# A change to a kernel

A Trainium2 kernel in Tile. Each change is traced through the code before it is run; then its result is given, and at the end why.

## The inputs

From the reference program:

~~~python
kernel_name = 'mk_xattn_ffn_d1_seqx_r4_3b9cda'
~~~

The reference program's inputs, by name, type and shape:

~~~text
x: float32 [8, 256, 512]
ctx_2048: float32 [8, 256, 512]
mask_Bx1x2048_fk1: float32 [8, 1, 512]
L0_xattn_Wq: float32 [256, 256]
L0_xattn_bq: float32 [256]
L0_xattn_Wk: float32 [256, 256]
L0_xattn_bk: float32 [256]
L0_xattn_Wv: float32 [256, 256]
L0_xattn_bv: float32 [256]
L0_ffn_router_w: float32 [8, 512]
L0_ffn_shared_gate: float32 [352, 512]
L0_ffn_shared_up: float32 [352, 512]
L0_ffn_shared_down: float32 [512, 352]
L0_ffn_w_gate: float32 [8, 352, 512]
L0_ffn_w_up: float32 [8, 352, 512]
L0_ffn_w_down: float32 [8, 512, 352]
~~~

## The kernel

This version passes the check below.

~~~python
from collections import deque
from contextlib import ExitStack
import concourse.bass as bass
import concourse.tile as tile
from concourse import mybir
from concourse.masks import make_identity
from concourse._compat import with_exitstack
F32 = mybir.dt.float32
BF16 = mybir.dt.bfloat16
AF = mybir.ActivationFunctionType
ALU = mybir.AluOpType
AX = mybir.AxisListType
PSUM = bass.MemoryType.PSUM
P = 128
B, C, T = 8, 256, 512
HEADS, HD = 16, 16
E, I = 8, 352
NKC = T // P
ICH = [(0, 128), (128, 128), (256, 96)]
BIG = 1.0e6
EPS = 1e-5
NG = 4
NSTEP = 4
@with_exitstack
def xattn_ffn_kernel(
    ctx: ExitStack,
    tc: tile.TileContext,
    x: bass.AP,
    src: bass.AP,
    mask: bass.AP,
    Wq: bass.AP,
    bq: bass.AP,
    Wk: bass.AP,
    bk: bass.AP,
    Wv: bass.AP,
    bv: bass.AP,
    router_w: bass.AP,
    shared_gate: bass.AP,
    shared_up: bass.AP,
    shared_down: bass.AP,
    w_gate: bass.AP,
    w_up: bass.AP,
    w_down: bass.AP,
    out: bass.AP,
):
    nc = tc.nc
    def pool(name, bufs, **kw):
        return ctx.enter_context(tc.tile_pool(name=name, bufs=bufs, **kw))
    const = pool("const", 1)
    wts = pool("wts", 1)
    one = pool("one", 1)
    two = pool("two", 2)
    three = pool("three", 3)
    four = pool("four", 4)
    ps_s = pool("ps_s", 2, space=PSUM)
    ps_av = pool("ps_av", 1, space=PSUM)
    ps_m = pool("ps_m", 3, space=PSUM)
    turn = [0]
    def evacuate(dst, ps):
        turn[0] ^= 1
        if turn[0]:
            nc.vector.tensor_copy(dst, ps)
        else:
            nc.scalar.copy(dst, ps)
    ident = const.tile([P, P], F32, name="ident")
    make_identity(nc, ident)
    negid = const.tile([P, P], F32, name="negid")
    nc.vector.tensor_scalar(negid, ident, -1.0, None, ALU.mult)
    rowis = const.tile([P, 32], F32, name="rowis")
    nc.vector.tensor_reduce(rowis, ident.rearrange("p (j r) -> p r j", j=4), AX.X, ALU.add)
    R16, R17, R18 = (rowis[:, r : r + 1] for r in (16, 17, 18))
    colq = const.tile([P, NG], F32, name="colq")
    colk = const.tile([P, NG], F32, name="colk")
    ck = const.tile([P, 1], F32, name="ck")
    ak = const.tile([P, 1], F32, name="ak")
    cq = const.tile([P, 1], F32, name="cq")
    aq = const.tile([P, 1], F32, name="aq")
    nc.vector.memset(colq, 0.0)
    nc.vector.memset(colk, 0.0)
    for col, bias in ((colq, bq), (colk, bk)):
        by_head = bias.rearrange("(g j d) -> j d g", j=4, d=HD)
        for j in range(4):
            nc.sync.dma_start(out=col[32 * j : 32 * j + HD, :], in_=by_head[j])
    nc.vector.tensor_scalar(cq, R16, -1.0, None, ALU.mult)
    nc.vector.tensor_sub(aq, R16, R17)
    nc.vector.tensor_scalar(aq, aq, BIG, None, ALU.mult)
    nc.vector.tensor_add(ck, R16, R17)
    nc.vector.tensor_add(ck, ck, R18)
    nc.vector.tensor_add(ak, ck, R17)
    nc.vector.tensor_scalar(ak, ak, -1.0, 1.0, ALU.mult, ALU.add)
    nc.vector.tensor_scalar(colq, colq, 0.25, aq, ALU.mult, ALU.add)
    nc.vector.tensor_scalar(colk, colk, ck, None, ALU.add)
    sel = const.tile([P, 4, 32], F32, name="sel")
    pack = const.tile([P, 4, HD], F32, name="pack")
    ident_j = ident.rearrange("p (j r) -> p j r", j=4)
    for odd in range(2):
        r = HD * (1 - odd)
        nc.vector.tensor_copy(sel[:, odd::2, :], ident_j[:, odd::2, r : r + 1].to_broadcast([P, 2, 32]))
        nc.vector.tensor_copy(pack[:, odd::2, :], ident_j[:, odd::2, HD * odd : HD * odd + HD])
    sel = sel.rearrange("p j r -> p (j r)")
    pack = pack.rearrange("p j d -> p (j d)")
    mhalf = const.tile([P, 2], F32, name="mhalf")
    nc.gpsimd.memset(mhalf, -0.5)
    rank = const.tile([P, E], F32, name="rank")
    for e in range(E):
        nc.gpsimd.memset(rank[:, e : e + 1], float(E - e))
    bvb = const.tile([P, C], F32, name="bvb")
    nc.sync.dma_start(out=bvb, in_=bv.partition_broadcast(P))
    NM = []
    for i in range(2):
        nm = const.tile([P, NSTEP, P], F32, name=f"nm{i}")
        nc.gpsimd.memset(nm, 0.0)
        NM.append(nm)
    WqT = wts.tile([P, 2, NG, 4, 32], F32, name="WqT")
    WkT = wts.tile([P, 2, NG, 4, 32], F32, name="WkT")
    WvT = wts.tile([P, 2, C], F32, name="WvT")
    nc.gpsimd.memset(WqT, 0.0)
    nc.gpsimd.memset(WkT, 0.0)
    def load_square(W):
        nat = four.tile([P, 2, C], F32, tag="acc", name="wnat")
        nc.sync.dma_start(out=nat, in_=W.rearrange("(o p) c -> p o c", p=P))
        pt = ps_m.tile([P, 2, 2, P], F32, tag="mm", name="pt")
        for kc in range(2):
            for oh in range(2):
                nc.tensor.transpose(pt[:, kc, oh, :], nat[:, oh, kc * P : (kc + 1) * P], ident)
        return pt.rearrange("p k o c -> p k (o c)")
    pt = load_square(Wq)
    for kc in range(2):
        nc.scalar.mul(
            WqT[:, kc, :, :, 0:HD].rearrange("p g j d -> p (g j) d"),
            pt[:, kc, :].rearrange("p (h d) -> p h d", d=HD),
            0.25,
        )
    pt = load_square(Wk)
    for kc in range(2):
        nc.vector.tensor_copy(
            WkT[:, kc, :, :, 0:HD].rearrange("p g j d -> p (g j) d"),
            pt[:, kc, :].rearrange("p (h d) -> p h d", d=HD),
        )
    pt = load_square(Wv)
    nc.scalar.copy(WvT, pt)
    mnat = one.tile([B * 4, P], F32, name="mnat")
    nc.sync.dma_start(out=mnat, in_=mask.rearrange("b o (c p) -> (b o c) p", p=P))
    mcol = const.tile([P, B * 4], F32, name="mcol")
    pt = ps_m.tile([P, B * 4], F32, tag="mm", name="pt")
    nc.tensor.transpose(pt, mnat, ident[: B * 4, : B * 4])
    nc.vector.tensor_copy(mcol, pt)
    guT = wts.tile([P, E, 2, NKC, I], BF16, name="guT")
    dT = wts.tile([P, E, 3, T], BF16, name="dT")
    sguT = wts.tile([P, 2, NKC, I], F32, name="sguT")
    sdT = wts.tile([P, 3, T], F32, name="sdT")
    rT = wts.tile([P, NKC, E], F32, name="rT")
    def load_router():
        nat = four.tile([E, T], F32, tag="acc", name="wnat")
        nc.sync.dma_start(out=nat, in_=router_w)
        pt = ps_m.tile([P, NKC, E], F32, tag="mm", name="pt")
        for kc in range(NKC):
            nc.tensor.transpose(pt[:, kc, :], nat[:, kc * P : (kc + 1) * P], ident[:E, :E])
        nc.vector.tensor_copy(rT, pt)
    def weight_thunks():
        def up_rows(W, dst, ic):
            i0, n = ICH[ic]
            nat = four.tile([P, T], F32, tag="acc", name="wnat")
            nc.sync.dma_start(out=nat[:n, :], in_=W[i0 : i0 + n, :])
            def go():
                pt = ps_m.tile([P, NKC, P], F32, tag="mm", name="pt")
                for kc in range(NKC):
                    nc.tensor.transpose(pt[:, kc, :n], nat[:n, kc * P : (kc + 1) * P], ident[:n, :n])
                evacuate(dst[:, :, i0 : i0 + n], pt[:, :, :n])
            return go
        def down_rows(W, dst, hc):
            nat = four.tile([P, I], F32, tag="acc", name="wnat")
            nc.sync.dma_start(out=nat, in_=W[hc * P : (hc + 1) * P, :])
            def go():
                pt = ps_m.tile([P, 3, P], F32, tag="mm", name="pt")
                for ic, (i0, n) in enumerate(ICH):
                    nc.tensor.transpose(pt[:n, ic, :], nat[:, i0 : i0 + n], ident)
                cols = slice(hc * P, (hc + 1) * P)
                evacuate(dst[:, 0:2, cols], pt[:, 0:2, :])
                evacuate(dst[: ICH[2][1], 2, cols], pt[: ICH[2][1], 2, :])
            return go
        def of(gate, up, down, gu, d):
            for m, W in ((0, gate), (1, up)):
                for ic in range(3):
                    yield lambda W=W, m=m, ic=ic: up_rows(W, gu[:, m], ic)
            for hc in range(NKC):
                yield lambda hc=hc: down_rows(down, d, hc)
        todo = list(of(shared_gate, shared_up, shared_down, sguT, sdT))
        for e in range(E):
            todo += of(w_gate[e], w_up[e], w_down[e], guT[:, e], dT[:, e])
        ahead = deque()
        def one_more():
            while todo and len(ahead) < 2:
                ahead.append(todo.pop(0)())
            ahead.popleft()()
        return [load_router] + [one_more] * len(todo)
    def norm_stats(rows, n, tag):
        mv = two.tile([P, n, 2], F32, tag=f"mv{tag}", name="mv")
        for i in range(n):
            st = two.tile([P, 6], F32, tag=f"st{tag}", name="st")
            nc.vector.bn_stats(st, rows[i])
            nc.vector.bn_aggr(mv[:, i, :], st)
        ve = two.tile([P, n], F32, tag=f"ve{tag}", name="ve")
        nc.vector.tensor_scalar(ve, mv[:, :, 1], EPS, None, ALU.add)
        rs = two.tile([P, n], F32, tag=f"rs{tag}", name="rs")
        nc.gpsimd.tensor_tensor(rs, ve, mhalf[:, :n], ALU.pow)
        return mv, rs
    S = {}
    def load_batch(b):
        xt = two.tile([P, 2, T], F32, tag="x", name=f"x{b}")
        nc.sync.dma_start(out=xt, in_=x[b].rearrange("(h p) t -> p h t", p=P))
        mb = two.tile([P, T], F32, tag="mb", name=f"mb{b}")
        nc.sync.dma_start(out=mb, in_=mask[b, 0].partition_broadcast(P))
        ct = one.tile([P, 2, T], F32, tag="ctx", name=f"ctx{b}")
        nc.sync.dma_start(out=ct, in_=src[b].rearrange("(h p) t -> p h t", p=P))
        S[b] = {"x": xt, "mb": mb, "ctx": ct}
    def start_batch(b):
        s = S[b]
        xt, mb, ct = s["x"], s["mb"], s["ctx"]
        mbq = one.tile([P, T], F32, tag="mbq", name=f"mbq{b}")
        mbk = one.tile([P, T], F32, tag="mbk", name=f"mbk{b}")
        nc.vector.tensor_scalar(mbq, mb, cq, None, ALU.add)
        nc.vector.tensor_scalar(mbk, mb, ak, ck, ALU.mult, ALU.add)
        mv, rs = norm_stats([xt[:, i, :] for i in range(2)], 2, "a")
        xm = one.tile([P, 2, T], F32, tag="xm", name=f"xm{b}")
        for i in range(2):
            nc.gpsimd.tensor_mul(ct[:, i, :], ct[:, i, :], mb)
            nc.vector.tensor_scalar(
                xm[:, i, :], xt[:, i, :], mv[:, i, 0:1], rs[:, i : i + 1], ALU.subtract, ALU.mult
            )
            nc.gpsimd.tensor_mul(xm[:, i, :], xm[:, i, :], mb)
        s.update(mbq=mbq, mbk=mbk, xm=xm)
    def project_v(b):
        V = two.tile([P, 4, HEADS // 2, 3, HD], F32, tag="V", name=f"V{b}")
        nc.gpsimd.memset(V[:, :, :, 1, :].rearrange("p s h d -> p (s h) d"), 1.0)
        ct = S[b]["ctx"]
        by_pair = lambda t: t.rearrange("p (h o d) -> p o h d", o=2, d=HD)
        for sc in range(4):
            ps = ps_m.tile([P, C], F32, tag="mm", name="psv")
            for kc in range(2):
                nc.tensor.matmul(
                    ps, ct[:, kc, sc * P : (sc + 1) * P], WvT[:, kc, :], start=(kc == 0), stop=(kc == 1)
                )
            for odd in range(2):
                nc.vector.scalar_tensor_tensor(
                    V[:, sc, :, 2 * odd, :],
                    by_pair(bvb)[:, odd], mcol[:, b * 4 + sc : b * 4 + sc + 1], by_pair(ps)[:, odd],
                    ALU.mult, ALU.add,
                )
        S[b]["V"] = V
    QK = {}
    def project_qk(G):
        b, g = divmod(G, NG)
        s = S[b]
        got = []
        for nm, W, rhs, mbx, col in (
            ("q", WqT, s["xm"], s["mbq"], colq),
            ("k", WkT, s["ctx"], s["mbk"], colk),
        ):
            ps = ps_m.tile([P, T], F32, tag="mm", name="ps" + nm)
            for kc in range(2):
                nc.tensor.matmul(
                    ps, W[:, kc, g].rearrange("p j r -> p (j r)"), rhs[:, kc, :], start=(kc == 0), stop=(kc == 1)
                )
            t = three.tile([P, T], F32, tag=nm, name=f"{nm}{G}")
            nc.vector.scalar_tensor_tensor(t, mbx, col[:, g : g + 1], ps, ALU.mult, ALU.add)
            got.append(t)
        QK[G] = tuple(got)
    def row_max(G, tci, half):
        q, k = QK[G]
        ps = ps_s.tile([P, 2, T], F32, tag="s", name="s1")
        for jj in range(2):
            r = slice(32 * (2 * half + jj), 32 * (2 * half + jj) + 32)
            nc.tensor.matmul(ps[:, jj, :], q[r, tci * P : (tci + 1) * P], k[r, :], start=True, stop=True)
        c0 = 64 * half + 18
        nc.vector.reduce_max(NM[G % 2][:, tci, c0 : c0 + 33 : 32], ps, axis=AX.X)
    def take_max(G):
        q, _ = QK[G]
        ps = ps_m.tile([P, T], F32, tag="mm", name="psn")
        for tci in range(NSTEP):
            nc.tensor.matmul(ps[:, tci * P : (tci + 1) * P], NM[G % 2][:, tci, :], negid, start=True, stop=True)
        nc.vector.tensor_add(q, q, ps)
    ET = {}
    def exp_scores(G, sc, half):
        q, k = QK[G]
        if (G, sc) not in ET:
            ET[G, sc] = {}
        ps = ps_s.tile([P, 2, T], F32, tag="s", name="s2")
        for jj in range(2):
            r = slice(32 * (2 * half + jj), 32 * (2 * half + jj) + 32)
            nc.tensor.matmul(ps[:, jj, :], k[r, sc * P : (sc + 1) * P], q[r, :], start=True, stop=True)
        e = three.tile([P, 2, T], F32, tag="e", name="e")
        nc.scalar.activation(e, ps, AF.Exp)
        ET[G, sc][half] = e
    AVT = {}
    def attend(G, sc):
        b, g = divmod(G, NG)
        V = S[b]["V"]
        if sc == 0:
            AVT[G] = ps_av.tile([P, T], F32, tag="av", name="av")
        et = ET.pop((G, sc))
        for j in (2, 3, 0, 1):
            nc.tensor.matmul(
                AVT[G][32 * j : 32 * j + 32, :],
                V[:, sc, 2 * g + j // 2, j % 2 : j % 2 + 2, :].rearrange("p o d -> p (o d)"),
                et[j // 2][:, j % 2, :],
                start=(sc == 0),
                stop=(sc == NSTEP - 1),
            )
    UT = {}
    def divide(G):
        b = G // NG
        u = two.tile([P, T], F32, tag="u", name=f"u{G}")
        nc.scalar.copy(u, AVT.pop(G))
        ps = ps_m.tile([P, T], F32, tag="mm", name="psd")
        nc.tensor.matmul(ps, sel, u, start=True, stop=True)
        rd = one.tile([P, T], F32, tag="rd", name="rd")
        nc.vector.reciprocal(rd, ps)
        nc.gpsimd.tensor_mul(rd, rd, S[b]["mb"])
        nc.gpsimd.tensor_mul(u, u, rd)
        UT[G] = u
    def residual(b, tt):
        s = S[b]
        ps = ps_m.tile([P, T], F32, tag="mm", name="psx")
        for i in range(2):
            nc.tensor.matmul(
                ps[64 * i : 64 * i + 64, :], pack, UT.pop(4 * b + 2 * tt + i), start=True, stop=True
            )
        acc = four.tile([P, T], F32, tag="acc", name=f"acc{b}_{tt}")
        nc.vector.tensor_add(acc, s["x"][:, tt, :], ps)
        mv, rs = norm_stats([acc], 1, "f")
        xn = one.tile([P, T], F32, tag="xn", name="xn")
        nc.vector.tensor_scalar(xn, acc, mv[:, 0, 0:1], rs[:, 0:1], ALU.subtract, ALU.mult)
        nc.gpsimd.tensor_add(acc, acc, xn)
        s["acc", tt] = acc
        s["xn", tt] = xn
    def turn_tokens(b, tt):
        s = S[b]
        xn = s.pop(("xn", tt))
        if tt == 0:
            s["xT"] = two.tile([P, NKC, C], F32, tag="xT", name=f"xT{b}")
            s["xTb"] = two.tile([P, NKC, C], BF16, tag="xTb", name=f"xTb{b}")
        ps = ps_m.tile([P, NKC, P], F32, tag="mm", name="pst")
        for kc in range(NKC):
            nc.tensor.transpose(ps[:, kc, :], xn[:, kc * P : (kc + 1) * P], ident)
        cols = slice(tt * P, (tt + 1) * P)
        nc.scalar.copy(s["xT"][:, :, cols], ps)
        nc.gpsimd.tensor_copy(s["xTb"][:, :, cols], s["xT"][:, :, cols])
    def route(b):
        xT = S[b]["xT"]
        sm = lambda nm, n=E: two.tile([P, 2, n], F32, tag="r_" + nm, name=nm)
        wide = lambda t: t.to_broadcast([P, 2, E])
        ps = ps_m.tile([P, 2, E], F32, tag="mm", name="psr")
        for tt in range(2):
            for kc in range(NKC):
                nc.tensor.matmul(
                    ps[:, tt, :], xT[:, kc, tt * P : (tt + 1) * P], rT[:, kc, :],
                    start=(kc == 0), stop=(kc == NKC - 1),
                )
        w = sm("w")
        nc.vector.tensor_copy(w, ps)
        m = sm("m", 1)
        nc.vector.reduce_max(m[:, :, 0], w, axis=AX.X)
        nc.vector.tensor_sub(w, w, wide(m))
        nc.scalar.activation(w, w, AF.Exp)
        nc.vector.reduce_sum(m[:, :, 0], w, axis=AX.X)
        nc.vector.reciprocal(m, m)
        nc.vector.tensor_mul(w, w, wide(m))
        left = w
        hits = []
        rank2 = rank.rearrange("p (o e) -> p o e", o=1).to_broadcast([P, 2, E])
        for i in range(2):
            best = sm("best", 1)
            hit = sm(f"hit{i}")
            nc.vector.reduce_max(best[:, :, 0], left, axis=AX.X)
            nc.vector.tensor_tensor(hit, left, wide(best), ALU.is_equal)
            nc.vector.tensor_mul(hit, hit, rank2)
            first = sm("first", 1)
            nc.vector.reduce_max(first[:, :, 0], hit, axis=AX.X)
            nc.vector.tensor_tensor(hit, hit, wide(first), ALU.is_equal)
            hits.append(hit)
            if i == 0:
                left = sm("left")
                nc.vector.scalar_tensor_tensor(left, hit, -2.0, w, ALU.mult, ALU.add)
        nc.vector.tensor_add(hits[0], hits[0], hits[1])
        comb16 = two.tile([P, 2, E], BF16, tag="r_comb16", name="comb16")
        nc.vector.tensor_mul(comb16, w, hits[0])
        comb = sm("comb")
        nc.vector.tensor_scalar(comb, comb16, 0.5, None, ALU.mult)
        S[b]["comb"] = comb
    def gate_up(b, gu, xT, dt, tag):
        h = two.tile([P, 3, C], dt, tag="h" + tag, name="h", bufs=1 if dt == F32 else 2)
        def product(ps, m, ic):
            i0, n = ICH[ic]
            for kc in range(NKC):
                nc.tensor.matmul(
                    ps, gu[:, m, kc, i0 : i0 + n], xT[:, kc, :], start=(kc == 0), stop=(kc == NKC - 1)
                )
        pg = ps_m.tile([P, 2, C], F32, tag="mm", name="pg")
        pu = ps_m.tile([P, 2, C], F32, tag="mm", name="pu")
        for m, ps in ((0, pg), (1, pu)):
            for ic in range(2):
                product(ps[:, ic, :], m, ic)
        th = two.tile([P, 2, C], F32, tag="th", name="th")
        nc.scalar.activation(th, pg, AF.Tanh, scale=0.5)
        nc.vector.scalar_tensor_tensor(h[:, 0:2, :], th, 1.0, pu, ALU.add, ALU.mult)
        n = ICH[2][1]
        pgu = ps_m.tile([P, 2, C], F32, tag="mm", name="pgu")
        for m in range(2):
            product(pgu[:n, m, :], m, 2)
        th = two.tile([P, C], F32, tag="th", name="th")
        nc.scalar.activation(th[:n, :], pgu[:n, 0, :], AF.Tanh, scale=0.5)
        nc.vector.scalar_tensor_tensor(h[:n, 2, :], th[:n, :], 1.0, pgu[:n, 1, :], ALU.add, ALU.mult)
        return h
    def down(b, h, d, e):
        s = S[b]
        for tt in range(2):
            ps = ps_m.tile([P, T], F32, tag="mm", name="psy")
            for ic, (i0, n) in enumerate(ICH):
                nc.tensor.matmul(
                    ps, h[:n, ic, tt * P : (tt + 1) * P], d[:n, ic, :], start=(ic == 0), stop=(ic == 2)
                )
            acc = s["acc", tt]
            scale = 0.5 if e is None else s["comb"][:, tt, e : e + 1]
            nc.vector.scalar_tensor_tensor(acc, ps, scale, acc, ALU.mult, ALU.add)
    def ffn_thunks(b):
        hs = {}
        def gu_of(e):
            s = S[b]
            if e is None:
                hs[e] = gate_up(b, sguT, s["xT"], F32, "s")
            else:
                hs[e] = gate_up(b, guT[:, e], s["xTb"], BF16, "")
        def down_of(e):
            down(b, hs.pop(e), sdT if e is None else dT[:, e], e)
        def store():
            for tt in range(2):
                nc.sync.dma_start(out=out[b, tt * P : (tt + 1) * P, :], in_=S[b]["acc", tt])
            del S[b]
        units = [None] + list(range(E))
        todo = [lambda: gu_of(None), lambda: route(b)]
        for before, e in zip(units, units[1:]):
            todo += [lambda e=e: gu_of(e), lambda e=before: down_of(e)]
        return todo + [lambda: down_of(units[-1]), store]
    last = B * NG
    queue = deque()
    def fill(steps):
        n = -(-len(queue) // max(steps, 1))
        for _ in range(n):
            queue.popleft()()
    load_batch(0)
    start_batch(0)
    project_qk(0)
    project_qk(1)
    project_v(0)
    for st in range(NSTEP):
        for half in range(2):
            row_max(0, st, half)
    take_max(0)
    queue.extend(weight_thunks())
    steps_left = NG * NSTEP
    for G in range(last + 1):
        b, g = divmod(G, NG)
        for st in range(NSTEP):
            if G < last:
                for half in range(2):
                    if G + 1 < last:
                        row_max(G + 1, st, half)
                    exp_scores(G, st, 1 - half)
            if st > 0 and G < last:
                attend(G, st - 1)
            if G > 0:
                pb, pg = divmod(G - 1, NG)
                if st == 0:
                    attend(G - 1, NSTEP - 1)
                    divide(G - 1)
                elif st == 1 and pg % 2 == 1:
                    residual(pb, pg // 2)
                elif st == 2 and pg % 2 == 1:
                    turn_tokens(pb, pg // 2)
                elif st == 3 and pg == 3:
                    assert not queue
                    queue.extend(ffn_thunks(pb))
                    steps_left = NG * NSTEP
            if G < last:
                if g == 1 and st == 0 and b + 1 < B:
                    load_batch(b + 1)
                if g == 2 and st == 0 and b + 1 < B:
                    start_batch(b + 1)
                if g == 3 and st == 1 and b + 1 < B:
                    project_v(b + 1)
                if st == 2 and G + 2 < last:
                    project_qk(G + 2)
                if st == 3 and G + 1 < last:
                    take_max(G + 1)
            fill(steps_left)
            steps_left -= 1
    while queue:
        queue.popleft()()
_INS = [
    "x", "ctx_2048", "mask_Bx1x2048_fk1",
    "L0_xattn_Wq", "L0_xattn_bq", "L0_xattn_Wk", "L0_xattn_bk", "L0_xattn_Wv", "L0_xattn_bv",
    "L0_ffn_router_w", "L0_ffn_shared_gate", "L0_ffn_shared_up", "L0_ffn_shared_down",
    "L0_ffn_w_gate", "L0_ffn_w_up", "L0_ffn_w_down",
]
_OUTS = [((B, C, T), "float32")]
def kernel(**inputs):
    import numpy as _np
    import concourse.bacc as _bacc
    import concourse.tile as _tile
    from concourse import mybir as _mybir
    from concourse.bass_utils import run_bass_kernel_spmd as _run
    nc = _bacc.Bacc("TRN2", target_bir_lowering=False, num_devices=1)
    arrays, args = {}, []
    for name in _INS:
        a = _np.ascontiguousarray(inputs[name])
        arrays[f"in_{name}_dram"] = a
        args.append(nc.dram_tensor(f"in_{name}_dram", a.shape, _mybir.dt.from_np(a.dtype), kind="ExternalInput").ap())
    for i, (shape, dtype) in enumerate(_OUTS):
        dt = _mybir.dt.from_np(_np.dtype(dtype))
        args.append(nc.dram_tensor(f"out_{i}_dram", shape, dt, kind="ExternalOutput").ap())
    with _tile.TileContext(nc) as tc:
        xattn_ffn_kernel(tc, *args)
    r = _run(nc, [arrays], core_ids=[0])
    got = tuple(r.results[0][f"out_{i}_dram"] for i in range(len(_OUTS)))
    return got[0]
~~~

## The check

Each version is built for the chip and then run in the instruction-level simulator with its race detector on. The run must end, and the outputs must be finite and agree with the reference within bounds. A version can fail by a data race, a semaphore race, a deadlock, NaN or inf, wrong values, a read of memory that it has not written, or a refusal by the build. The simulator fills memory that was never written with NaN and refuses most reads of bytes that still belong to an earlier tile. Tile gives a tile its slot at its first write; tiles of one tag take their slots in the order in which the code first writes them, while other ready work may be reordered; a deadlock over slots is found when the kernel is built.

## Change 1, to the kernel above

~~~diff
--- before.py
+++ after.py
@@ -44,6 +44,7 @@
     out: bass.AP,
 ):
     nc = tc.nc
+    ctx.enter_context(tc.manual_schedule())
     def pool(name, bufs, **kw):
         return ctx.enter_context(tc.tile_pool(name=name, bufs=bufs, **kw))
     const = pool("const", 1)
@@ -51,7 +52,7 @@
     one = pool("one", 1)
     two = pool("two", 2)
     three = pool("three", 3)
-    four = pool("four", 4)
+    seven = pool("seven", 7)
     ps_s = pool("ps_s", 2, space=PSUM)
     ps_av = pool("ps_av", 1, space=PSUM)
     ps_m = pool("ps_m", 3, space=PSUM)
@@ -117,7 +118,7 @@
     nc.gpsimd.memset(WqT, 0.0)
     nc.gpsimd.memset(WkT, 0.0)
     def load_square(W):
-        nat = four.tile([P, 2, C], F32, tag="acc", name="wnat")
+        nat = seven.tile([P, 2, C], F32, tag="acc", name="wnat")
         nc.sync.dma_start(out=nat, in_=W.rearrange("(o p) c -> p o c", p=P))
         pt = ps_m.tile([P, 2, 2, P], F32, tag="mm", name="pt")
         for kc in range(2):
@@ -151,7 +152,7 @@
     sdT = wts.tile([P, 3, T], F32, name="sdT")
     rT = wts.tile([P, NKC, E], F32, name="rT")
     def load_router():
-        nat = four.tile([E, T], F32, tag="acc", name="wnat")
+        nat = seven.tile([E, T], F32, tag="acc", name="wnat")
         nc.sync.dma_start(out=nat, in_=router_w)
         pt = ps_m.tile([P, NKC, E], F32, tag="mm", name="pt")
         for kc in range(NKC):
@@ -160,7 +161,7 @@
     def weight_thunks():
         def up_rows(W, dst, ic):
             i0, n = ICH[ic]
-            nat = four.tile([P, T], F32, tag="acc", name="wnat")
+            nat = seven.tile([P, T], F32, tag="acc", name="wnat")
             nc.sync.dma_start(out=nat[:n, :], in_=W[i0 : i0 + n, :])
             def go():
                 pt = ps_m.tile([P, NKC, P], F32, tag="mm", name="pt")
@@ -169,7 +170,7 @@
                 evacuate(dst[:, :, i0 : i0 + n], pt[:, :, :n])
             return go
         def down_rows(W, dst, hc):
-            nat = four.tile([P, I], F32, tag="acc", name="wnat")
+            nat = seven.tile([P, I], F32, tag="acc", name="wnat")
             nc.sync.dma_start(out=nat, in_=W[hc * P : (hc + 1) * P, :])
             def go():
                 pt = ps_m.tile([P, 3, P], F32, tag="mm", name="pt")
@@ -185,15 +186,18 @@
                     yield lambda W=W, m=m, ic=ic: up_rows(W, gu[:, m], ic)
             for hc in range(NKC):
                 yield lambda hc=hc: down_rows(down, d, hc)
-        todo = list(of(shared_gate, shared_up, shared_down, sguT, sdT))
-        for e in range(E):
-            todo += of(w_gate[e], w_up[e], w_down[e], guT[:, e], dT[:, e])
+        todo = []
+        for ex in [None] + list(range(E)):
+            if ex is None:
+                todo += of(shared_gate, shared_up, shared_down, sguT, sdT)
+            else:
+                todo += of(w_gate[ex], w_up[ex], w_down[ex], guT[:, ex], dT[:, ex])
         ahead = deque()
         def one_more():
-            while todo and len(ahead) < 2:
+            while todo and len(ahead) < 3:
                 ahead.append(todo.pop(0)())
             ahead.popleft()()
-        return [load_router] + [one_more] * len(todo)
+        return [(0.5, one_more)] * len(todo)
     def norm_stats(rows, n, tag):
         mv = two.tile([P, n, 2], F32, tag=f"mv{tag}", name="mv")
         for i in range(n):
@@ -230,12 +234,15 @@
             )
             nc.gpsimd.tensor_mul(xm[:, i, :], xm[:, i, :], mb)
         s.update(mbq=mbq, mbk=mbk, xm=xm)
-    def project_v(b):
-        V = two.tile([P, 4, HEADS // 2, 3, HD], F32, tag="V", name=f"V{b}")
-        nc.gpsimd.memset(V[:, :, :, 1, :].rearrange("p s h d -> p (s h) d"), 1.0)
+    def project_v(b, only=None):
+        if only in (None, 0):
+            V = two.tile([P, 4, HEADS // 2, 3, HD], F32, tag="V", name=f"V{b}")
+            nc.gpsimd.memset(V[:, :, :, 1, :].rearrange("p s h d -> p (s h) d"), 1.0)
+            S[b]["V"] = V
+        V = S[b]["V"]
         ct = S[b]["ctx"]
         by_pair = lambda t: t.rearrange("p (h o d) -> p o h d", o=2, d=HD)
-        for sc in range(4):
+        for sc in range(4) if only is None else [only]:
             ps = ps_m.tile([P, C], F32, tag="mm", name="psv")
             for kc in range(2):
                 nc.tensor.matmul(
@@ -247,16 +254,17 @@
                     by_pair(bvb)[:, odd], mcol[:, b * 4 + sc : b * 4 + sc + 1], by_pair(ps)[:, odd],
                     ALU.mult, ALU.add,
                 )
-        S[b]["V"] = V
     QK = {}
-    def project_qk(G):
+    def project_qk(G, side=None):
         b, g = divmod(G, NG)
         s = S[b]
-        got = []
-        for nm, W, rhs, mbx, col in (
+        got = QK.setdefault(G, [])
+        for i, (nm, W, rhs, mbx, col) in enumerate((
             ("q", WqT, s["xm"], s["mbq"], colq),
             ("k", WkT, s["ctx"], s["mbk"], colk),
-        ):
+        )):
+            if side not in (None, i):
+                continue
             ps = ps_m.tile([P, T], F32, tag="mm", name="ps" + nm)
             for kc in range(2):
                 nc.tensor.matmul(
@@ -265,7 +273,6 @@
             t = three.tile([P, T], F32, tag=nm, name=f"{nm}{G}")
             nc.vector.scalar_tensor_tensor(t, mbx, col[:, g : g + 1], ps, ALU.mult, ALU.add)
             got.append(t)
-        QK[G] = tuple(got)
     def row_max(G, tci, half):
         q, k = QK[G]
         ps = ps_s.tile([P, 2, T], F32, tag="s", name="s1")
@@ -308,17 +315,19 @@
                 stop=(sc == NSTEP - 1),
             )
     UT = {}
+    def divide_copy(G):
+        u = two.tile([P, T], F32, tag="u", name=f"u{G}")
+        nc.scalar.copy(u, AVT.pop(G))
+        UT[G] = u
     def divide(G):
         b = G // NG
-        u = two.tile([P, T], F32, tag="u", name=f"u{G}")
-        nc.scalar.copy(u, AVT.pop(G))
+        u = UT[G]
         ps = ps_m.tile([P, T], F32, tag="mm", name="psd")
         nc.tensor.matmul(ps, sel, u, start=True, stop=True)
         rd = one.tile([P, T], F32, tag="rd", name="rd")
         nc.vector.reciprocal(rd, ps)
         nc.gpsimd.tensor_mul(rd, rd, S[b]["mb"])
         nc.gpsimd.tensor_mul(u, u, rd)
-        UT[G] = u
     def residual(b, tt):
         s = S[b]
         ps = ps_m.tile([P, T], F32, tag="mm", name="psx")
@@ -326,10 +335,10 @@
             nc.tensor.matmul(
                 ps[64 * i : 64 * i + 64, :], pack, UT.pop(4 * b + 2 * tt + i), start=True, stop=True
             )
-        acc = four.tile([P, T], F32, tag="acc", name=f"acc{b}_{tt}")
+        acc = seven.tile([P, T], F32, tag="acc", name=f"acc{b}_{tt}")
         nc.vector.tensor_add(acc, s["x"][:, tt, :], ps)
         mv, rs = norm_stats([acc], 1, "f")
-        xn = one.tile([P, T], F32, tag="xn", name="xn")
+        xn = one.tile([P, T], F32, tag="rd", name="xn")
         nc.vector.tensor_scalar(xn, acc, mv[:, 0, 0:1], rs[:, 0:1], ALU.subtract, ALU.mult)
         nc.gpsimd.tensor_add(acc, acc, xn)
         s["acc", tt] = acc
@@ -388,115 +397,172 @@
         comb = sm("comb")
         nc.vector.tensor_scalar(comb, comb16, 0.5, None, ALU.mult)
         S[b]["comb"] = comb
-    def gate_up(b, gu, xT, dt, tag):
-        h = two.tile([P, 3, C], dt, tag="h" + tag, name="h", bufs=1 if dt == F32 else 2)
+    def gate_up(get, gu, dt, tag, hs, e):
+        t = {}
+        unit = 0.44 if dt == BF16 else 1.72
         def product(ps, m, ic):
             i0, n = ICH[ic]
+            xT = get()
             for kc in range(NKC):
                 nc.tensor.matmul(
                     ps, gu[:, m, kc, i0 : i0 + n], xT[:, kc, :], start=(kc == 0), stop=(kc == NKC - 1)
                 )
-        pg = ps_m.tile([P, 2, C], F32, tag="mm", name="pg")
-        pu = ps_m.tile([P, 2, C], F32, tag="mm", name="pu")
-        for m, ps in ((0, pg), (1, pu)):
-            for ic in range(2):
-                product(ps[:, ic, :], m, ic)
-        th = two.tile([P, 2, C], F32, tag="th", name="th")
-        nc.scalar.activation(th, pg, AF.Tanh, scale=0.5)
-        nc.vector.scalar_tensor_tensor(h[:, 0:2, :], th, 1.0, pu, ALU.add, ALU.mult)
+        def whole(m):
+            t[m] = ps_m.tile([P, 2, C], F32, tag="mm", name="pg" if m == 0 else "pu")
+        def gate():
+            th = two.tile([P, 2, C], F32, tag="th", name="th")
+            nc.scalar.activation(th, t[0], AF.Tanh, scale=0.5)
+            t["th"] = th
+        def first():
+            hs[e] = two.tile([P, 3, C], dt, tag="h" + tag, name="h", bufs=1 if dt == F32 else 2)
+            nc.vector.scalar_tensor_tensor(hs[e][:, 0:2, :], t["th"], 1.0, t[1], ALU.add, ALU.mult)
         n = ICH[2][1]
-        pgu = ps_m.tile([P, 2, C], F32, tag="mm", name="pgu")
-        for m in range(2):
-            product(pgu[:n, m, :], m, 2)
-        th = two.tile([P, C], F32, tag="th", name="th")
-        nc.scalar.activation(th[:n, :], pgu[:n, 0, :], AF.Tanh, scale=0.5)
-        nc.vector.scalar_tensor_tensor(h[:n, 2, :], th[:n, :], 1.0, pgu[:n, 1, :], ALU.add, ALU.mult)
-        return h
-    def down(b, h, d, e):
+        def rest(m):
+            if m == 0:
+                t["gu"] = ps_m.tile([P, 2, C], F32, tag="mm", name="pgu")
+            product(t["gu"][:n, m, :], m, 2)
+        def last():
+            th = two.tile([P, C], F32, tag="th", name="th")
+            nc.scalar.activation(th[:n, :], t["gu"][:n, 0, :], AF.Tanh, scale=0.5)
+            nc.vector.scalar_tensor_tensor(hs[e][:n, 2, :], th[:n, :], 1.0, t["gu"][:n, 1, :], ALU.add, ALU.mult)
+        def part(m, ic, *more):
+            def go():
+                if ic == 0:
+                    whole(m)
+                product(t[m][:, ic, :], m, ic)
+                for f in more:
+                    f()
+            return unit, go
+        return [
+            part(0, 0), part(0, 1, gate), part(1, 0), part(1, 1, first),
+            (unit, lambda: rest(0)), (unit, lambda: (rest(1), last())),
+        ]
+    def down(b, h, d, e, tt):
         s = S[b]
-        for tt in range(2):
-            ps = ps_m.tile([P, T], F32, tag="mm", name="psy")
-            for ic, (i0, n) in enumerate(ICH):
-                nc.tensor.matmul(
-                    ps, h[:n, ic, tt * P : (tt + 1) * P], d[:n, ic, :], start=(ic == 0), stop=(ic == 2)
-                )
-            acc = s["acc", tt]
-            scale = 0.5 if e is None else s["comb"][:, tt, e : e + 1]
-            nc.vector.scalar_tensor_tensor(acc, ps, scale, acc, ALU.mult, ALU.add)
-    def ffn_thunks(b):
+        ps = ps_m.tile([P, T], F32, tag="mm", name="psy")
+        for ic, (i0, n) in enumerate(ICH):
+            nc.tensor.matmul(
+                ps, h[:n, ic, tt * P : (tt + 1) * P], d[:n, ic, :], start=(ic == 0), stop=(ic == 2)
+            )
+        acc = s["acc", tt]
+        scale = 0.5 if e is None else s["comb"][:, tt, e : e + 1]
+        nc.vector.scalar_tensor_tensor(acc, ps, scale, acc, ALU.mult, ALU.add)
+    def ffn_units(b):
         hs = {}
         def gu_of(e):
-            s = S[b]
             if e is None:
-                hs[e] = gate_up(b, sguT, s["xT"], F32, "s")
-            else:
-                hs[e] = gate_up(b, guT[:, e], s["xTb"], BF16, "")
+                return gate_up(lambda: S[b]["xT"], sguT, F32, "s", hs, e)
+            return gate_up(lambda: S[b]["xTb"], guT[:, e], BF16, "", hs, e)
         def down_of(e):
-            down(b, hs.pop(e), sdT if e is None else dT[:, e], e)
-        def store():
-            for tt in range(2):
-                nc.sync.dma_start(out=out[b, tt * P : (tt + 1) * P, :], in_=S[b]["acc", tt])
-            del S[b]
+            d = sdT if e is None else dT[:, e]
+            cost = 2.6 if e is None else 0.66
+            return [(cost, lambda tt=tt: down(b, hs[e], d, e, tt)) for tt in range(2)]
+        def store(tt):
+            nc.sync.dma_start(out=out[b, tt * P : (tt + 1) * P, :], in_=S[b]["acc", tt])
         units = [None] + list(range(E))
-        todo = [lambda: gu_of(None), lambda: route(b)]
+        todo = [gu_of(None) + [(1.6, lambda: route(b))]]
         for before, e in zip(units, units[1:]):
-            todo += [lambda e=e: gu_of(e), lambda e=before: down_of(e)]
-        return todo + [lambda: down_of(units[-1]), store]
+            todo.append(gu_of(e) + down_of(before))
+        last = down_of(units[-1])
+        todo[-1] += [
+            (last[tt][0], lambda tt=tt: (last[tt][1](), store(tt))) for tt in range(2)
+        ]
+        return todo
     last = B * NG
+    LEAD = 2
     queue = deque()
-    def fill(steps):
-        n = -(-len(queue) // max(steps, 1))
-        for _ in range(n):
-            queue.popleft()()
+    done = [0.0, 0.0]
+    def spend(us):
+        done[0] += us
+    def fill(until):
+        while queue and done[0] < until:
+            us, go = queue.popleft()
+            go()
+            done[0] += us
     load_batch(0)
     start_batch(0)
     project_qk(0)
     project_qk(1)
     project_v(0)
-    for st in range(NSTEP):
-        for half in range(2):
-            row_max(0, st, half)
+    load_router()
+    for r in range(8):
+        row_max(0, r // 2, r % 2)
     take_max(0)
-    queue.extend(weight_thunks())
-    steps_left = NG * NSTEP
-    for G in range(last + 1):
-        b, g = divmod(G, NG)
-        for st in range(NSTEP):
-            if G < last:
-                for half in range(2):
-                    if G + 1 < last:
-                        row_max(G + 1, st, half)
-                    exp_scores(G, st, 1 - half)
-            if st > 0 and G < last:
-                attend(G, st - 1)
-            if G > 0:
-                pb, pg = divmod(G - 1, NG)
-                if st == 0:
-                    attend(G - 1, NSTEP - 1)
-                    divide(G - 1)
-                elif st == 1 and pg % 2 == 1:
-                    residual(pb, pg // 2)
-                elif st == 2 and pg % 2 == 1:
-                    turn_tokens(pb, pg // 2)
-                elif st == 3 and pg == 3:
-                    assert not queue
-                    queue.extend(ffn_thunks(pb))
-                    steps_left = NG * NSTEP
-            if G < last:
-                if g == 1 and st == 0 and b + 1 < B:
+    for r in range(LEAD):
+        row_max(1, r // 2, r % 2)
+    weights = weight_thunks()
+    PER = len(weights) // (E + 1)
+    EARLY = 5
+    FIXED = 8 * (1.0 + 0.45) + 0.9 + 1.8 + 0.9 + 0.45 + 0.5 + 2 * 0.9
+    for b in range(B):
+        if b == 0:
+            queue.extend(weights[: EARLY * PER])
+        else:
+            units = ffn_units(b - 1)
+            if b == 1:
+                for i in range(EARLY, E + 1):
+                    at = i - 3
+                    units[at] = units[at] + weights[i * PER : (i + 1) * PER]
+            for u in units:
+                queue.extend(u)
+        held = list(queue)
+        total = sum(us for us, _ in held) + NG * FIXED
+        if b > 0:
+            queue.clear()
+        done[0] = 0.0
+        for g in range(NG):
+            G = NG * b + g
+            for h in range(8):
+                n = 8 * g + h
+                st, half = divmod(h, 2)
+                R = 8 * (G + 1) + h + LEAD
+                if R // 8 < last:
+                    row_max(R // 8, (R % 8) // 2, R % 2)
+                exp_scores(G, st, 1 - half)
+                spend(1.0)
+                if h == 6 - LEAD + 1 and G + 1 < last:
+                    take_max(G + 1)
+                    spend(0.9)
+                if half == 0 and st > 0:
+                    attend(G, st - 1)
+                    spend(0.9)
+                if G > 0:
+                    pb, pg = divmod(G - 1, NG)
+                    if h == 0:
+                        attend(G - 1, NSTEP - 1)
+                        divide_copy(G - 1)
+                        spend(0.9)
+                    elif h == 1:
+                        divide(G - 1)
+                        spend(0.9)
+                    elif h == 4 and pg % 2 == 1:
+                        residual(pb, pg // 2)
+                        spend(1.8)
+                    elif h == 6 and pg % 2 == 1:
+                        turn_tokens(pb, pg // 2)
+                        spend(0.5)
+                        if pg == 3:
+                            queue.extend(held)
+                if g == 1 and h == 4 and b + 1 < B:
                     load_batch(b + 1)
-                if g == 2 and st == 0 and b + 1 < B:
+                if g == 2 and h == 1 and b + 1 < B:
                     start_batch(b + 1)
-                if g == 3 and st == 1 and b + 1 < B:
-                    project_v(b + 1)
-                if st == 2 and G + 2 < last:
-                    project_qk(G + 2)
-                if st == 3 and G + 1 < last:
-                    take_max(G + 1)
-            fill(steps_left)
-            steps_left -= 1
-    while queue:
-        queue.popleft()()
+                if g == 2 and h in (2, 3, 5, 7) and b + 1 < B:
+                    project_v(b + 1, (2, 3, 5, 7).index(h))
+                    spend(0.45)
+                if h in (2, 3) and G + 2 < last:
+                    project_qk(G + 2, h - 2)
+                    spend(1.8)
+                fill(total * (n + 1) / (8 * NG))
+        fill(1e9)
+    attend(last - 1, NSTEP - 1)
+    divide_copy(last - 1)
+    divide(last - 1)
+    residual(B - 1, 1)
+    turn_tokens(B - 1, 1)
+    for u in ffn_units(B - 1):
+        for _, go in u:
+            go()
 _INS = [
     "x", "ctx_2048", "mask_Bx1x2048_fk1",
     "L0_xattn_Wq", "L0_xattn_bq", "L0_xattn_Wk", "L0_xattn_bk", "L0_xattn_Wv", "L0_xattn_bv",
~~~

### Trace

1. The diff, hunk by hunk.
- `tc.manual_schedule()` is entered before the pools.
- Pool `four` (4) becomes `seven` (7), tag `acc`, 2048 bytes a slot.
- `weight_thunks`: three loads ahead; thunks become (cost, function) pairs; `load_router` is called directly.
- `project_v(b, only)` and `project_qk(G, side)` can run in pieces.
- `divide` is split into `divide_copy` and `divide`.
- `xn` moves to tag `rd` (one slot).
- `gate_up` becomes six pieces; `down` takes one `tt`; each `tt` is stored by its last piece; `del S[b]` goes.
- The main loop has eight steps per group, `row_max` runs LEAD=2 further ahead, and weights of experts 4 to 7 load in batch 1.

2. Space, per partition.
- const: ident 512, negid 512, rowis 128, six small columns 192, sel 512, pack 256, mhalf and rank 64, bvb 1024, nm 4096, mcol 128: 7424.
- wts: 4096+4096+2048+45056+24576+11264+6144+128 = 97408.
- one: mnat 512, ctx 4096, mbq 2048, mbk 2048, xm 4096, rd 2048: 14848.
- two: stats 512, x 8192, mb 4096, V 12288, u 4096, xT 8192, xTb 4096, router 896, hs 3072, h 3072, th 4096: 52608.
- three: q 6144, k 6144, e 12288: 24576. seven: 14336.
- Total 211200. The Trainium skill's SBUF page gives about 208 KiB usable. It fits with about 1,600 spare. PSUM: 4 + 1 + 3 = 8 banks, unchanged.

3. The body of `manual_schedule` is left out. If it keeps code order, it is enough that every slot is released by an instruction that stands earlier. The former order put four `e` tiles before the `attend` that frees two, so this is the main question for each tag.

4. Tag `e`, 3 slots. Does a fourth live tile appear? h=0: e(0,1), with e(G-1,3) both halves live: 3; then `attend(G - 1, NSTEP - 1)` frees two. h=1: 2 live. h=2: `exp_scores(G,1,1)` makes 3, then `attend(G, 0)` frees two. h=4 and h=6 repeat this. Maximum 3, and both halves exist before each `ET.pop`.

5. Tag `av`, 1 slot. AVT[G] is first written at h=2. The previous one is last read by `nc.scalar.copy(u, AVT.pop(G))` at h=0. Closed in every group, and after the loop for G=31.

6. q/k, 3 slots. `project_qk(G + 2, h - 2)` runs at h=2,3. q(G-1) and k(G-1) were last read at G-1, h=7, so the live set is G, G+1, G+2. At h=6, R=8(G+1)+8, so `row_max(G+2,0,0)` reads `QK[G+2]`, complete since h=3. `setdefault(G, [])` holds q then k, so the unpacking works.

7. Does `take_max(G + 1)` at h=5 come too early? At h=5, R=8(G+1)+7, the eighth piece, emitted at the top of the same step. The first two pieces of group 1 come from the loop over `range(LEAD)`, and G=0,h=0 begins at R=10. For G=30, group 31 ends at h=5, and R=256 is refused by `R // 8 < last`. NM[G%2] is rewritten for G+2 at G,h=6, after `take_max(G)` read it at G-1,h=5.

8. Batch inputs. ctx has one slot: its last readers are `project_qk(4b+3, 1)` at g=1,h=3, and `load_batch(b + 1)` comes at g=1,h=4. mbq, mbk and xm are rewritten at g=2,h=1, after those readers. `project_qk` for the next batch starts at g=2,h=2, after `start_batch`. x(b-1) is last read by `residual(b-1,1)` at g=0,h=4; mb(b-1) by `divide` at g=0,h=1; both precede the load. V(b-1) ends at g=0,h=0 and V(b+1) starts at g=2,h=2. Its four chunks at h=2,3,5,7 map to 0..3, and the ones are set with chunk 0.

9. Tag `u`, 2 slots: u(0), u(1) are popped at G=2,h=4; u(2) is written at G=3,h=0. `divide_copy` sets `UT[G]` before `divide` reads it at h=1. After the last group the calls come in the same order.

10. Can `rd` and `xn` hold the one slot against each other? `rd` lives only inside `divide` at h=1. `xn` is written at h=4 and last read by `turn_tokens` at h=6. The next `rd` is at the following group's h=1. No queue piece uses the tag. This closes.

11. Tag `acc`, 7 slots. Batch 0: at most 3 weight tiles plus acc0_0. Two loads stay in `ahead` after thunk 50. Batch 1: acc0_0 and acc0_1 live until `store`, acc1_0 from G=6, and weights 3: six. `fill(1e9)` stores both before acc1_1 at G=8. Would a strict ring rather than a free list block? The passing kernel holds acc0_0 from G=2 over about fifty weight loads with 4 slots, and under a ring it would not end; so any free slot is taken.

12. Weight order. Ninety thunks, PER=10. Batch 0 runs 50: shared and experts 0..3. In batch 1, i=5..8 are appended to units[2..5], while expert i-1 is computed in units[i]. Expert 4's ten transposes finish in unit 2, expert 7's in unit 5, its use is unit 8. The shared `one_more` pops in order, so the count of calls gives the content.

13. `gate_up` pieces. The queue can stop after any. Between pieces one `mm` tile is held: t[0] until `gate`, t[1] until `first`, t["gu"] until `last`. Other users hold one at a time: at most 2 of 3. Each group in a bank ends before the next `start`, so the Trainium skill's PSUM rule on open groups sharing a bank is not met. `th` from `gate` is read by `first`, two slots. bf16 h(e) and h(e+1) are live until `down_of(e)`: 2 slots. The fp32 `hs` is freed by `down(None)` in unit 1.

14. Queue timing. For b≥1 `queue.clear()` follows `held = list(queue)`, and `queue.extend(held)` runs at G=4b,h=6, after `turn_tokens(b-1,1)`. So xT, xTb and both accs exist. `get` and `hs[e]` are read only at execution. xT(b) at g=2 takes the second slot while b-1 is used; `fill(1e9)` frees that. `route` sets comb before the first expert `down`. For b=0 the weights stay queued. Batch 7 runs straight after the loop.

15. Names. `last` inside `ffn_units` and inside `gate_up` are locals; the outer `last = B * NG` is untouched. No `four` remains. `lambda tt=tt` binds each `tt`, and each store follows the last `down` of the same `tt`.

16. Weighing. Code order is itself a legal order for every tag, data arrive before each read, and the arithmetic is unchanged. The riskiest change is the shared `acc` tag in batch 1, closed by six live tiles against `pool("seven", 7)`; next is `xn` in the single `rd` slot, closed by `turn_tokens` at h=6. What stays open is the unseen body of `manual_schedule` and about 1,600 spare bytes. The forecast is a pass.

Verdict before the run: it passes the check (chance of passing: 88 in 100).

### Result

The version passed the check. It also gave the right result on a Trainium2 chip.

## Why change 1 passed

A near version deadlocked:

~~~text
DeadlockException: Deadlock detected!
Tile ctx1_451 (needed by I-452, InstDMACopy from kernel.py::219) is waiting for a slot of tag 'ctx' of pool 'one' (bufs=1); all of that tag's slots are held by ctx0_187.
If the tiles on a line above must be live at the same time, raise bufs= for their tag or give some of them another tag.
  line 588, in kernel: with _tile.TileContext(nc) as tc:
~~~

From that version to this one:

~~~diff
--- before.py
+++ after.py
@@ -544,7 +544,7 @@
                         if pg == 3:
                             queue.extend(held)
-                if g == 0 and h == 4 and b + 1 < B:
+                if g == 1 and h == 4 and b + 1 < B:
                     load_batch(b + 1)
-                if g == 2 and h == 0 and b + 1 < B:
+                if g == 2 and h == 1 and b + 1 < B:
                     start_batch(b + 1)
                 if g == 2 and h in (2, 3, 5, 7) and b + 1 < B:
~~~

The tightest place is tag `ctx` in pool `one`, which has one slot. The last reader of ctx(b) is the k projection for group 4b+3, made by `project_qk(G + 2, h - 2)` at g=1, h=3. The line `if g == 1 and h == 4 and b + 1 < B:` puts `load_batch(b + 1)` one step after the k side, so when ctx(b+1) asks for the slot, every reader of ctx(b) already stands earlier in the code.

The near version loaded at `g == 0 and h == 4`. For b=0 that is before `project_qk(3, 1)`, which still reads ctx0. Its message matches: `ctx1_451`, needed by I-452, waits while `ctx0_187` holds the only slot. The reader that would free it stands behind the load.

The rule comes from the code and the message: with `tc.manual_schedule()` entered, a one-slot tile needs its predecessor's last reader before its own first write, where that reader depends on something written after this write on the write's engine. The kernel before the change loaded at g=1, st=0, also ahead of `project_qk(G + 2)` at st=2. It lacked that line, and the freedom to reorder ready work likely protected it.

The other moved line, `start_batch` from h=0 to h=1, is not named by the message. By the code, both places follow the last readers of mbq, mbk and xm. That move alone was not run.

The trace in hindsight. The forecast was right. Step 8 decided it: last ctx reader at g=1,h=3, load at g=1,h=4.
Step 11 is false in "over about fifty weight loads". Before `residual(0, 0)` the passing kernel makes nine fills of six, 54 of 91 thunks. That has issued 54 of the 90 weight loads, so 36 remain. Its conclusion against a strict ring still stands.
The other sums hold on recount, including 211200 bytes, and the live counts for e, acc and mm.
Step 3 rested on the unseen body of `manual_schedule`. The near run's deadlock supports the code-order reading, and the pass settles that the build accepts this order and the space. The chip result settles correctness there for that run.

To carry over. When a kernel is put under a manual schedule, take each one-slot tag and check that the last reader of the old tile stands in the code before the first write of the next one, including loads issued ahead for the next batch.
